# Retuning the filler matmuls that keep TensorE busy in the attention loop and before the last quarter's routing

A Trainium2 kernel in raw Bass, reviewed for correctness before it was run.

## The reference

~~~python
import numpy as np
import jax
import jax.numpy as jnp
def _softmax(x, axis=-1):
    return jax.nn.softmax(x, axis=axis)
def _gelu(x):
    return jax.nn.gelu(x, approximate=True)
def _silu(x):
    return jax.nn.silu(x)
def _sigmoid(x):
    return jax.nn.sigmoid(x)
def _layernorm(x, axis=-1, eps=1e-05):
    m = jnp.mean(x, axis=axis, keepdims=True)
    v = jnp.var(x, axis=axis, keepdims=True)
    return (x - m) / jnp.sqrt(v + eps)
def _scatter_add(tgt, idx, src, axis=0):
    return tgt.at[idx].add(src)
def _segment_sum(src, seg, n):
    return jax.ops.segment_sum(src, seg, n)
kernel_name = 'mk_vit_tower_postln_d1_tok_img512_r4_b3beee'
def setup_inputs(seed: int=0):
    np.random.seed(seed)
    _w = jnp.asarray
    def _rec_inputs():
        import jax
        import jax.numpy as jnp
        _rk = jax.random.key(seed)
        x = 7.57192e-06 + 1.00007 * jax.random.normal(jax.random.fold_in(_rk, 1), (128, 64, 64, 3), jnp.float32)
        return x
    x = _rec_inputs()
    def _L0_tok_setup():
        import jax, jax.numpy as jnp
        import numpy as np
        B, H, W, C = (64, 224, 224, 3)
        P, D = (16, 128)
        LN_EPS = 0.001
        def _shift4(x):
            pad = lambda a, spec: jnp.pad(a, spec)
            right = pad(x[:, :, :-1, :], ((0, 0), (0, 0), (1, 0), (0, 0)))
            left = pad(x[:, :, 1:, :], ((0, 0), (0, 0), (0, 1), (0, 0)))
            down = pad(x[:, :-1, :, :], ((0, 0), (1, 0), (0, 0), (0, 0)))
            up = pad(x[:, 1:, :, :], ((0, 0), (0, 1), (0, 0), (0, 0)))
            return [right, left, down, up]
        key = jax.random.key(seed)
        k0, k1, k2 = jax.random.split(key, 3)
        x = jax.random.normal(k0, (B, H, W, C), jnp.float32)
        conv_w = jax.random.normal(k1, (P, P, 5 * C, D), jnp.float32) * 0.02
        conv_b = jnp.zeros((D,), jnp.float32)
        gamma = jnp.ones((D,), jnp.float32)
        beta = jnp.zeros((D,), jnp.float32)
        dense_w = jax.random.normal(k2, (D, D), jnp.float32) * 0.02
        dense_b = jnp.zeros((D,), jnp.float32)
        return {'x': x, 'conv_w': conv_w, 'conv_b': conv_b, 'gamma': gamma, 'beta': beta, 'dense_w': dense_w, 'dense_b': dense_b}
    _L0_tok_all = _L0_tok_setup()
    _L0_tok_in = {k: v for k, v in _L0_tok_all.items() if k in ('conv_w', 'conv_b', 'gamma', 'beta', 'dense_w', 'dense_b')}
    del _L0_tok_all
    def _L0_attn_setup():
        import jax, jax.numpy as jnp
        import numpy as np
        B, L, D, H = (2, 1024, 128, 8)
        DK = D // H
        SCALE = 1.0 / float(np.sqrt(DK))
        key = jax.random.key(seed)
        k1, k2, k3 = jax.random.split(key, 3)
        x = jax.random.normal(k1, (B, L, D), dtype=jnp.float32)
        w_qkv = jax.random.normal(k2, (3 * D, D), dtype=jnp.float32) * 0.02
        w_o = jax.random.normal(k3, (D, D), dtype=jnp.float32) * 0.02
        return {'x': x, 'w_qkv': w_qkv, 'w_o': w_o}
    _L0_attn_all = _L0_attn_setup()
    _L0_attn_in = {k: v for k, v in _L0_attn_all.items() if k in ('w_qkv', 'w_o')}
    del _L0_attn_all
    def _L0_ffn_setup():
        import jax, jax.numpy as jnp
        import numpy as np
        G = 4
        EPG = 4
        E = 16
        KG = 2
        K = 2
        GTP = 0.9
        TP = 0.9
        SCALE = 1.0 / float(np.sqrt(G))
        def _routing_weights(xf, Wr, br, Wgate, bgate):
            N = xf.shape[0]
            gp = jax.nn.softmax(xf @ Wr + br, axis=-1)
            order = jnp.argsort(-gp, axis=-1)
            sp_k = jnp.take_along_axis(gp, order, axis=-1)[:, :KG]
            idx_k = order[:, :KG]
            act = jnp.cumsum(sp_k, axis=-1) <= GTP
            act = act.at[:, 0].set(True)
            mp = sp_k * act
            rn = mp / (jnp.sum(mp, axis=-1, keepdims=True) + 1e-09)
            w_group = jnp.zeros((N, G), xf.dtype).at[jnp.arange(N)[:, None], idx_k].set(rn)
            ep = jax.nn.softmax(jnp.einsum('nd,gde->nge', xf, Wgate) + bgate, axis=-1)
            eorder = jnp.argsort(-ep, axis=-1)
            esp = jnp.take_along_axis(ep, eorder, axis=-1)[:, :, :K]
            eidx = eorder[:, :, :K]
            eact = jnp.cumsum(esp, axis=-1) <= TP
            eact = eact.at[:, :, 0].set(True)
            emp = esp * eact
            ern = emp / (jnp.sum(emp, axis=-1, keepdims=True) + 1e-09)
            w_exp = jnp.zeros((N, G, EPG), xf.dtype).at[jnp.arange(N)[:, None, None], jnp.arange(G)[None, :, None], eidx].set(ern)
            return (w_group[:, :, None] * w_exp * SCALE).reshape(N, E)
        key = jax.random.key(seed)
        ks = jax.random.split(key, 6)
        B, T, D, H = (2, 256, 128, 512)
        x = jax.random.normal(ks[0], (B, T, D), jnp.float32)
        Wr = jax.random.normal(ks[1], (D, G), jnp.float32) * 0.02
        br = jnp.zeros((G,), jnp.float32)
        Wgate = jax.random.normal(ks[2], (G, D, EPG), jnp.float32) * 0.02
        bgate = jnp.zeros((G, EPG), jnp.float32)
        W1 = jax.random.normal(ks[3], (E, D, H), jnp.float32) * 0.02
        W3 = jax.random.normal(ks[4], (E, D, H), jnp.float32) * 0.02
        W2 = jax.random.normal(ks[5], (E, H, D), jnp.float32) * 0.02
        return {'x': x, 'Wr': Wr, 'br': br, 'Wgate': Wgate, 'bgate': bgate, 'W1': W1, 'W3': W3, 'W2': W2}
    _L0_ffn_all = _L0_ffn_setup()
    _L0_ffn_in = {k: v for k, v in _L0_ffn_all.items() if k in ('Wr', 'br', 'Wgate', 'bgate', 'W1', 'W3', 'W2')}
    del _L0_ffn_all
    return {'x': x, 'L0_tok_conv_w': _L0_tok_in['conv_w'], 'L0_tok_conv_b': _L0_tok_in['conv_b'], 'L0_tok_gamma': _L0_tok_in['gamma'], 'L0_tok_beta': _L0_tok_in['beta'], 'L0_tok_dense_w': _L0_tok_in['dense_w'], 'L0_tok_dense_b': _L0_tok_in['dense_b'], 'L0_attn_w_qkv': _L0_attn_in['w_qkv'], 'L0_attn_w_o': _L0_attn_in['w_o'], 'L0_ffn_Wr': _L0_ffn_in['Wr'], 'L0_ffn_br': _L0_ffn_in['br'], 'L0_ffn_Wgate': _L0_ffn_in['Wgate'], 'L0_ffn_bgate': _L0_ffn_in['bgate'], 'L0_ffn_W1': _L0_ffn_in['W1'], 'L0_ffn_W3': _L0_ffn_in['W3'], 'L0_ffn_W2': _L0_ffn_in['W2']}
def reference(x, L0_tok_conv_w, L0_tok_conv_b, L0_tok_gamma, L0_tok_beta, L0_tok_dense_w, L0_tok_dense_b, L0_attn_w_qkv, L0_attn_w_o, L0_ffn_Wr, L0_ffn_br, L0_ffn_Wgate, L0_ffn_bgate, L0_ffn_W1, L0_ffn_W3, L0_ffn_W2):
    import jax
    import jax.numpy as jnp
    def _L0_tok_ref(x, conv_w, conv_b, gamma, beta, dense_w, dense_b):
        import jax, jax.numpy as jnp
        import numpy as np
        B, H, W, C = (64, 224, 224, 3)
        P, D = (16, 128)
        LN_EPS = 0.001
        def _shift4(x):
            pad = lambda a, spec: jnp.pad(a, spec)
            right = pad(x[:, :, :-1, :], ((0, 0), (0, 0), (1, 0), (0, 0)))
            left = pad(x[:, :, 1:, :], ((0, 0), (0, 0), (0, 1), (0, 0)))
            down = pad(x[:, :-1, :, :], ((0, 0), (1, 0), (0, 0), (0, 0)))
            up = pad(x[:, 1:, :, :], ((0, 0), (0, 1), (0, 0), (0, 0)))
            return [right, left, down, up]
        xs = jnp.concatenate([x, *_shift4(x)], axis=-1)
        y = jax.lax.conv_general_dilated(xs, conv_w, window_strides=(P, P), padding='VALID', dimension_numbers=('NHWC', 'HWIO', 'NHWC')) + conv_b
        y = y.reshape(y.shape[0], -1, D)
        mu = jnp.mean(y, axis=-1, keepdims=True)
        var = jnp.mean(jnp.square(y - mu), axis=-1, keepdims=True)
        y = (y - mu) * jax.lax.rsqrt(var + LN_EPS) * gamma + beta
        return y @ dense_w + dense_b
    def _L0_attn_ref(x, w_qkv, w_o):
        import jax, jax.numpy as jnp
        import numpy as np
        B, L, D, H = (2, 1024, 128, 8)
        DK = D // H
        SCALE = 1.0 / float(np.sqrt(DK))
        b, l, d = x.shape
        qkv = (x @ w_qkv.T).reshape(b, l, 3, H, DK).transpose(2, 0, 3, 1, 4)
        q, k, v = (qkv[0], qkv[1], qkv[2])
        scores = jnp.einsum('bhld,bhmd->bhlm', q, k) * SCALE
        attn = jax.nn.softmax(scores, axis=-1)
        ctx = jnp.einsum('bhlm,bhmd->bhld', attn, v)
        ctx = ctx.transpose(0, 2, 1, 3).reshape(b, l, d)
        return ctx @ w_o.T
    def _L0_ffn_ref(x, Wr, br, Wgate, bgate, W1, W3, W2):
        import jax, jax.numpy as jnp
        import numpy as np
        G = 4
        EPG = 4
        E = 16
        KG = 2
        K = 2
        GTP = 0.9
        TP = 0.9
        SCALE = 1.0 / float(np.sqrt(G))
        def _routing_weights(xf, Wr, br, Wgate, bgate):
            N = xf.shape[0]
            gp = jax.nn.softmax(xf @ Wr + br, axis=-1)
            order = jnp.argsort(-gp, axis=-1)
            sp_k = jnp.take_along_axis(gp, order, axis=-1)[:, :KG]
            idx_k = order[:, :KG]
            act = jnp.cumsum(sp_k, axis=-1) <= GTP
            act = act.at[:, 0].set(True)
            mp = sp_k * act
            rn = mp / (jnp.sum(mp, axis=-1, keepdims=True) + 1e-09)
            w_group = jnp.zeros((N, G), xf.dtype).at[jnp.arange(N)[:, None], idx_k].set(rn)
            ep = jax.nn.softmax(jnp.einsum('nd,gde->nge', xf, Wgate) + bgate, axis=-1)
            eorder = jnp.argsort(-ep, axis=-1)
            esp = jnp.take_along_axis(ep, eorder, axis=-1)[:, :, :K]
            eidx = eorder[:, :, :K]
            eact = jnp.cumsum(esp, axis=-1) <= TP
            eact = eact.at[:, :, 0].set(True)
            emp = esp * eact
            ern = emp / (jnp.sum(emp, axis=-1, keepdims=True) + 1e-09)
            w_exp = jnp.zeros((N, G, EPG), xf.dtype).at[jnp.arange(N)[:, None, None], jnp.arange(G)[None, :, None], eidx].set(ern)
            return (w_group[:, :, None] * w_exp * SCALE).reshape(N, E)
        B, T, D = x.shape
        xf = x.reshape(-1, D)
        tw = _routing_weights(xf, Wr, br, Wgate, bgate)
        out = jnp.zeros_like(xf)
        for e in range(E):
            h = jax.nn.silu(xf @ W1[e]) * (xf @ W3[e])
            out = out + tw[:, e:e + 1] * (h @ W2[e])
        return out.reshape(B, T, D)
    h = _L0_tok_ref(x, L0_tok_conv_w, L0_tok_conv_b, L0_tok_gamma, L0_tok_beta, L0_tok_dense_w, L0_tok_dense_b)
    h = _layernorm(h + _L0_attn_ref(h, L0_attn_w_qkv, L0_attn_w_o), axis=-1)
    h = _layernorm(h + _L0_ffn_ref(h, L0_ffn_Wr, L0_ffn_br, L0_ffn_Wgate, L0_ffn_bgate, L0_ffn_W1, L0_ffn_W3, L0_ffn_W2), axis=-1)
    return h
_drawn_inputs = setup_inputs
def setup_inputs(seed=0):
    import zlib
    import numpy as np
    out = dict(_drawn_inputs(seed))
    spreads = {'L0_tok_conv_b': (0.0, 0.1),
     'L0_tok_gamma': (1.0, 0.2),
     'L0_tok_beta': (0.0, 0.1),
     'L0_tok_dense_b': (0.0, 0.1),
     'L0_ffn_br': (0.0, 0.8),
     'L0_ffn_bgate': (0.0, 0.8)}
    factors = {'L0_attn_w_qkv': 2.738,
     'L0_ffn_Wr': 8.0,
     'L0_ffn_Wgate': 8.0,
     'L0_ffn_W1': 8.0,
     'L0_ffn_W3': 8.0,
     'L0_ffn_W2': 8.0}
    for name, (base, spread) in spreads.items():
        noise = np.random.default_rng([zlib.crc32(name.encode()), seed]).standard_normal(out[name].shape)
        drawn = base * np.exp(spread * noise) if base else spread * noise
        out[name] = jnp.asarray(drawn.astype(out[name].dtype))
    for name, factor in factors.items():
        out[name] = (out[name] * factor).astype(out[name].dtype)
    return out
~~~

## The kernel before

This version passed the check below.

Parts that the change does not touch are left out, as marked.

~~~python
from contextlib import ExitStack
import concourse.bass as bass
from concourse import mybir
ALU = mybir.AluOpType
ACT = mybir.ActivationFunctionType
AX = mybir.AxisListType
F32 = mybir.dt.float32
I32 = mybir.dt.int32
U32 = mybir.dt.uint32
P = 128
D = 128
TOKENS = 2048
QT = 512
NQ = TOKENS // QT
TPQ = QT // P
IMG = 16
IPQ = QT // IMG
HEADS = 8
DK = D // HEADS
SCALE = DK ** -0.5
NB = IPQ // 4
G = 4
EPG = 4
E = G * EPG
GR = G + 1
HID = 512
HC = HID // P
TILES = TOKENS // P
CH = 8
RIM = 96
CAP = TOKENS + P
DUMMY = E * CAP
ROWS = DUMMY + 4 * P
META = E + 1
ROW = D + META
WEXP = 2 * HID + HC * D
MAXT = P
K = 4
SKIP = 4 * ROWS
TOK_EPS = 1e-3
LN_EPS = 1e-5
def build_program(nc, xmain, xrim, taps, wrim, conv_b, gamma, beta, dense_w, dense_b, wqkv_t,
# ... lines 43 to 46 left out
    with ctx:
        def sb(name, shape, dt=F32):
            return ctx.enter_context(nc.sbuf_tensor(name, shape, dt))
        def sem(name):
            return ctx.enter_context(nc.semaphore(name))
        bank = [ctx.enter_context(nc.psum_tensor(f"bank{i}", [P, 512], F32)) for i in range(8)]
        NORM, QB = bank[0], bank[0]
        CONV = [bank[0], bank[2], bank[0], bank[0]]
        TOKM, ATT = bank[1], bank[1]
        VT, CTX = bank[2:4], bank[2:4]
        SC, KB, VB = bank[4:6], bank[4], bank[5]
        PT, X1T, CNT = bank[6], bank[6], bank[6]
        H0T, LG, CTXT = bank[7], bank[7], bank[7]
        ident = sb("ident", [P, P])
# ... lines 61 to 108 left out
        R = TPQ * GR
# ... lines 110 to 247 left out
        def _(sp):
# ... lines 249 to 320 left out
            H = TILES // 2
# ... lines 322 to 389 left out
        def _(ac):
# ... lines 391 to 416 left out
            def x1_turned_out(q):
                ac.wait_ge(x1t_ps, q + 1)
                ac.activation(x1T[:, :], X1T[:, :], ACT.Copy).then_inc(x1t_ok, 1)
            def normed(q):
                ac.wait_ge(ynt_ok, q + 1)
                ac.activation(yT[:, q % 2, :], NORM[:, :], ACT.Identity, bias=bet[:, 0:1],
                              scale=gam[:, 0:1]).then_inc(yt_ok, 1)
            def embedded(q):
# ... lines 425 to 455 left out
            for q in range(NQ):
                values(q, (0, 1))
                if q:
                    attention_normed(q - 1, range(TPQ))
                else:
                    values(q, (2, 3))
                ac.wait_ge(sh_ok, q + 1)
# ... lines 463 to 522 left out
        def _(dve):
# ... lines 524 to 569 left out
            NH = NB * HEADS // 2
# ... lines 571 to 736 left out
            dve.wait_ge(dve_s, c[0])
            nc.vector.tensor_copy(tmp4[:, 2:3], tile_no[:, :]).then_inc(table_ok, 1)
            npairs = dve.value_load(pairs[0:1, 0:1], min_val=1, max_val=40)
            def put_xt(i, s):
                dve.wait_ge(xt_ps, i + 1)
                nc.vector.tensor_copy(xT[:, s, :], bank[7][:, 0:P]).then_inc(xt_ok, 1)
            def gated(i, s):
                dve.wait_ge(act_ok, i + 1)
                nc.vector.tensor_tensor(gu[:, s, :, :].rearrange("p c t -> p (c t)"), act[:, s, :],
                                        bank[2 * s + 1][:, :], ALU.mult).then_inc(gu_ok, 1)
            put_xt(0, 0)
            put_xt(1, 1)
            gated(0, 0)
            dve.wait_ge(up_ps, 1)
            put_xt(2, 0)
            gated(1, 1)
            nc.vector.memset(tmp4[:, 3:4], 0.0).then_inc(yw_ok, 1)
            with dve.Fori(0, npairs) as j:
                for s in range(2):
                    i = j * 2 + (s + 1)
                    p_ = 1 - s
                    dve.wait_ge(up_ps, i + 1)
                    put_xt(i + 2, p_)
                    dve.wait_ge(gut_ps, i)
                    gated(i + 1, s)
                    e = dve.value_load(expert_row[0:1, bass.ds(j * 2 + s, 1)], min_val=0, max_val=E - 1)
                    dve.wait_ge(y_ps, i)
                    dve.wait_ge(added[s], j * 16 + 16)
                    nc.vector.tensor_copy(ids[:, s:s + 1], meta[:, bass.ds((j * 2 + s) * META + E, 1)].bitcast(I32)
                                          ).then_inc(ids_ok, 1)
                    dve.wait_ge(ids_ok, i)
                    nc.vector.tensor_scalar(yw[:, s, :], bank[6][:, 0:D],
                                            meta[:, bass.ds((j * 2 + s) * META + e, 1)], None,
                                            ALU.mult).then_inc(yw_ok, 1)
            H = TILES // 2
            for h in range(2):
                dve.wait_ge(sums_in[h], 32)
                a0, a1 = acc[:, 0, h * H:(h + 1) * H, :], acc[:, 1, h * H:(h + 1) * H, :]
                step(nc.vector.tensor_tensor(a0, a0, a1, ALU.add))
                settled()
                stats(lambda t: acc[:, 0, h * H + t, :], st6b, mvb, H)
                r = rstdb[:, h * H:(h + 1) * H]
                rsqrt(r, mvb[:, :, 1], LN_EPS, H)
                nc.vector.scalar_tensor_tensor(out=shift[:, h * H:(h + 1) * H], in0=mvb[:, :, 0], scalar=-1.0,
                                               in1=r, op0=ALU.mult, op1=ALU.mult).then_inc(shift_ok, 1)
                for t in range(H // 2):
                    i = h * H + t
                    last = nc.vector.tensor_scalar(acc[:, 0, i, :], acc[:, 0, i, :], mvb[:, t, 0:1],
                                                   rstdb[:, i:i + 1], ALU.subtract, ALU.mult)
                last.then_inc(fin_ok, 1)
        @block.tensor
        def _(pe):
            T = nc.tensor
            pe.wait_ge(wconv_ok, 1)
            def conv(q):
                s = q % 2
                pe.wait_ge(x_in[s], 32 * (q // 2 + 1))
                if q == 2:
                    pe.wait_ge(q_ok, 1)
                for ch in range(CH):
                    k = P if ch < 6 else RIM
                    last = T.matmul(CONV[q][:, :], wconv[0:k, ch, :], xcol[0:k, s, ch, :],
                                    start=(ch == 0), stop=(ch == CH - 1))
                last.then_inc(conv_ok, 1)
            def transposes(dst, src):
                for t in range(TPQ):
                    last = T.transpose(dst[:, t * P:(t + 1) * P], src(t), ident[:, :])
                return last
            tile = lambda a: (lambda t: a[:, t * P:(t + 1) * P])
            of_image = lambda a, i: a[:, :, :].rearrange("p h t -> p (h t)")[:, i:HEADS * QT:IPQ]
            held = ident[:, :].rearrange("p (c m) -> p c m", m=2 * IMG)[:, :, 0:IMG]
            b3 = lambda a: a.rearrange("p (c m) -> p c m", m=IMG)
            def keep_clock(dst, n):
                for _ in range(n):
                    T.matmul(dst[:, :], ident[:, :], wqkv[:, 0:3 * D], start=True, stop=True)
            def tokens_out(q):
                pe.wait_ge(yct_ok, q + 1)
                if q > 1:
                    pe.wait_ge(res_ok, q - 1)
                transposes(TOKM, lambda t: ycT[:, q % 2, t * P:(t + 1) * P]).then_inc(ytok_ok, 1)
            def norm_back(q):
                pe.wait_ge(yn_ok, q + 1)
                if q:
                    pe.wait_ge(yct_ok, min(q + 2, NQ))
                transposes(NORM, lambda t: yn[:, t, :]).then_inc(ynt_ok, 1)
            def dense(q):
                pe.wait_ge(yt_ok, q + 1)
                if q > 1:
                    pe.wait_ge(lsh_ok, q - 1)
                T.matmul(H0T[:, :], dw[:, :], yT[:, q % 2, :], start=True, stop=True).then_inc(h0t_ps, 1)
            def keys(q):
                pe.wait_ge(h0t_ok, q + 1)
                T.matmul(KB[:, :], wqkv[:, D:2 * D], h0T[:, :], start=True, stop=True).then_inc(k_ps, 1)
            def values(q):
                T.matmul(VB[:, :], wqkv[:, 2 * D:3 * D], h0T[:, :], start=True, stop=True).then_inc(v_ps, 1)
            def queries(q):
                if q == 1:
                    pe.wait_ge(yct_ok, NQ)
                T.matmul(QB[:, :], wqkv[:, 0:D], h0T[:, :], start=True, stop=True).then_inc(q_ps, 1)
            def scores(q):
                pe.wait_ge(kblk_in, 128 * (q + 1))
                pe.wait_ge(q_ok, q + 1)
                pe.wait_ge(v_ok, q + 1)
                pe.wait_ge(zeros, 4)
                for i in range(IPQ):
                    j, c = i // 4, i % 4
                    last = T.matmul(SC[j // 4][32 * c:32 * c + 32, (j % 4) * P:(j % 4 + 1) * P],
                                    qT[:, i * IMG:i * IMG + 32], kblk[:, :, i * IMG:(i + 1) * IMG],
                                    start=True, stop=True)
                last.then_inc(sc_ps, 1)
            def value_fills(q, fills):
                for f in fills:
                    if f == 0:
                        pe.wait_ge(vblk_in, 128 * (q + 1))
                    if f >= 2:
                        pe.wait_ge(vt_act, 8 * q + f - 1)
                    for i in range(4 * f, 4 * f + 4):
                        last = T.transpose(VT[f % 2][:, (i % 4) * D:(i % 4 + 1) * D],
                                           of_image(vblkT, i), ident[:, :])
                    last.then_inc(vt_ps, 1)
            def probs_back(q):
                pe.wait_ge(pn_ok, q + 1)
                for j in range(NB):
                    last = T.matmul(b3(PT[:, j * 64:(j + 1) * 64]),
                                    sc[:, j * HEADS:(j + 1) * HEADS, :].rearrange("p h m -> p (h m)"), held,
                                    start=True, stop=True)
                last.then_inc(pt_ps, 1)
            def context(q):
                pe.wait_ge(pt_ok, q + 1)
                pe.wait_ge(vt_act, 8 * q + 8)
                for i in range(IPQ):
                    j, c = i // 4, i % 4
                    last = T.matmul(CTX[j // 4][32 * c:32 * c + 32, (j % 4) * P:(j % 4 + 1) * P],
                                    pT[:, i * IMG:i * IMG + 32], vblk[:, i, :], start=True, stop=True)
                    if i % 16 == 15:
                        last.then_inc(ctx_ps, 1)
            def context_back(q):
                if q:
                    pe.wait_ge(lsh_ok, q)
                for j in range(NB):
                    pe.wait_ge(ctx_act, 2 * q + j // 4 + 1)
                    last = T.matmul(b3(CTXT[:, j * 64:(j + 1) * 64]), ctxs[:, j, :], held,
                                    start=True, stop=True)
                last.then_inc(ctxt_ps, 1)
            def attention_out(q):
                pe.wait_ge(ctx_ok, q + 1)
                pe.wait_ge(yn_ok, min(q + 2, NQ))
                for t in range(TPQ):
                    T.matmul(ATT[:, t * P:(t + 1) * P], yT[:, q % 2, t * P:(t + 1) * P], dw[:, :],
                             start=True, stop=False)
                    last = T.matmul(ATT[:, t * P:(t + 1) * P], ctxT[:, t * P:(t + 1) * P], wo[:, :],
                                    start=False, stop=True)
                last.then_inc(att_ps, 1)
            def x1_turned(q):
                pe.wait_ge(x1_ok, q + 1)
                if q == NQ - 1:
                    pe.wait_ge(x1_dve, 1)
                if q:
                    pe.wait_ge(idx_ok, q)
                transposes(X1T, lambda t: x1[:, q * TPQ + t, :]).then_inc(x1t_ps, 1)
            def router(q):
                pe.wait_ge(x1t_ok, q + 1)
                for t in range(TPQ):
                    last = T.matmul(LG[:, t * GR * 4:(t + 1) * GR * 4], x1T[:, t * P:(t + 1) * P], wr[:, :],
                                    start=True, stop=True)
                last.then_inc(lg_ps, 1)
            def counts(q):
                pe.wait_ge(sel_ok, q + 1)
                pe.wait_ge(ident_ok, 7)
                selv = sel[:, :, :].rearrange("p t e -> p (t e)")
                T.matmul(CNT[:, 0:64], before[:, :], selv, start=True, stop=False)
                for k in range(1, TPQ):
                    T.matmul(CNT[:, k * E:64], ones[:, :], selv[:, 0:64 - k * E], start=False, stop=(k == TPQ - 1))
                for t in range(TPQ):
                    last = T.matmul(CNT[:, 64:80], ones[:, :], sel[:, t, :], start=(t == 0), stop=(t == TPQ - 1))
                last.then_inc(count_ps, 1)
            conv(0)
            pe.wait_ge(ident_ok, 1)
            tokens_out(0)
            conv(1)
            pe.wait_ge(dma_c, 160)
            norm_back(0)
            tokens_out(1)
            dense(0)
            keys(0)
            values(0)
            queries(0)
            conv(2)
            for q in range(NQ):
                if q and q + 1 < NQ:
                    tokens_out(q + 1)
                scores(q)
                value_fills(q, (0, 1, 2, 3))
                if q:
                    x1_turned(q - 1)
                value_fills(q, (4, 5))
                if q:
                    router(q - 1)
                value_fills(q, (6, 7))
                if q + 1 < NQ:
                    keep_clock(NORM[:, 0:3 * D], 4 if q else 0)
                    norm_back(q + 1)
                    dense(q + 1)
                if q == 0:
                    conv(3)
                if q == NQ - 1:
                    keep_clock(PT[:, 0:3 * D], 5)
                probs_back(q)
                if q + 1 < NQ:
                    keys(q + 1)
                context(q)
                if q + 1 < NQ:
                    values(q + 1)
                context_back(q)
                if q + 1 < NQ:
                    queries(q + 1)
                if q:
                    counts(q - 1)
                attention_out(q)
            keep_clock(X1T[:, 0:3 * D], 0)
            x1_turned(NQ - 1)
            router(NQ - 1)
            counts(NQ - 1)
            pe.wait_ge(tcol_ok, 1)
            T.matmul(CNT[0:1, 0:P], tcol[:, 2:3], ident[:, :], start=True, stop=True)
            T.matmul(CNT[0:1, P:2 * P], tcol[:, 3:4], ident[:, :], start=True, stop=True).then_inc(trow_ps, 1)
            pe.wait_ge(table_ok, 1)
            pe.wait_ge(w_in, 16 * E)
            npairs = pe.value_load(pairs[0:1, 0:1], min_val=1, max_val=40)
            def x_transpose(i, s, loads):
                pe.wait_ge(xtile_in[s], loads)
                T.transpose(bank[7][:, 0:P], xin[:, s, :], ident[:, :]).then_inc(xt_ps, 1)
            def up(i, s):
                e = pe.value_load(expert_row[0:1, bass.ds(i, 1)], min_val=0, max_val=E - 1)
                pe.wait_ge(xt_ok, i + 1)
                T.matmul(bank[2 * s][:, :], xT[:, s, :], wall[:, bass.ds(e * WEXP, HID)], start=True, stop=True)
                T.matmul(bank[2 * s + 1][:, :], xT[:, s, :], wall[:, bass.ds(e * WEXP + HID, HID)],
                         start=True, stop=True).then_inc(up_ps, 1)
            def hidden_transpose(i, s):
                pe.wait_ge(gu_ok, i + 1)
                for c4 in range(HC):
                    last = T.transpose(bank[4 + s][:, c4 * P:(c4 + 1) * P], gu[:, s, c4, :], ident[:, :])
                last.then_inc(gut_ps, 1)
            def down(i, s):
                e = pe.value_load(expert_row[0:1, bass.ds(i, 1)], min_val=0, max_val=E - 1)
                pe.wait_ge(gut_ok, i + 1)
                for c4 in range(HC):
                    last = T.matmul(bank[6][:, 0:D], guT[:, s, c4, :],
                                    wall[:, bass.ds(e * WEXP + 2 * HID + c4 * D, D)],
                                    start=(c4 == 0), stop=(c4 == HC - 1))
                last.then_inc(y_ps, 1)
            x_transpose(0, 0, 32)
            pe.wait_ge(xt_ok, 1)
            x_transpose(1, 1, 32)
            up(0, 0)
            up(1, 1)
            pe.wait_ge(xt_ok, 2)
            x_transpose(2, 0, 64)
            hidden_transpose(0, 0)
            with pe.Fori(0, npairs) as j:
                for s in range(2):
                    i = j * 2 + (s + 1)
                    pe.wait_ge(gu_ok, i)
                    up(i + 1, s)
                    pe.wait_ge(xt_ok, i + 2)
                    x_transpose(i + 2, 1 - s, j * 32 + 64 + 32 * s)
                    hidden_transpose(i, 1 - s)
                    pe.wait_ge(yw_ok, i)
                    down(i - 1, s)
def host_layout(x, conv_w):
    import numpy as np
    x = np.asarray(x)
    w = np.asarray(conv_w)
    B = x.shape[0]
    S = 16
    xp = np.zeros((B, 66, 66, 3), x.dtype)
    xp[:, 1:65, 1:65] = x
    main = x.reshape(B, 4, S, 4, S, 3).transpose(2, 4, 5, 0, 1, 3).reshape(6, P, NQ, QT)
    main = np.ascontiguousarray(main.transpose(2, 1, 0, 3))
    cols = np.stack([xp[:, 1:65, 0:64:S], xp[:, 1:65, 17:66:S]])
    cols = cols.reshape(2, B, 4, S, 4, 3).transpose(0, 3, 5, 1, 2, 4).reshape(RIM, NQ, QT)
    rows = np.stack([xp[:, 0:64:S, 1:65], xp[:, 17:66:S, 1:65]])
    rows = rows.reshape(2, B, 4, 4, S, 3).transpose(0, 4, 5, 1, 2, 3).reshape(RIM, NQ, QT)
    rim = np.ascontiguousarray(np.stack([cols, rows]).transpose(2, 1, 0, 3))
    c, r, l, d, u = (w[:, :, 3 * i:3 * i + 3] for i in range(5))
    t = np.zeros((5, S, S, 3, D), w.dtype)
    t[0] = c
    t[1][:, :-1] = r[:, 1:]
    t[2][:, 1:] = l[:, :-1]
    t[3][:-1] = d[1:]
    t[4][1:] = u[:-1]
    taps = np.ascontiguousarray(t.reshape(5, 6, P, D).transpose(2, 0, 1, 3))
    wrim = np.stack([np.stack([r[:, 0], l[:, S - 1]]).reshape(RIM, D),
                     np.stack([d[0], u[S - 1]]).reshape(RIM, D)])
    return main, rim, taps, np.ascontiguousarray(wrim.transpose(1, 0, 2))
def kernel(**inputs):
    import numpy as np
    import concourse.bacc as bacc
    from concourse.bass_utils import run_bass_kernel_spmd
    g = {k: np.asarray(v) for k, v in inputs.items()}
    main, rim, taps, wrim = host_layout(g["x"], g["L0_tok_conv_w"])
    wroute = np.concatenate([g["L0_ffn_Wr"], g["L0_ffn_Wgate"].transpose(1, 0, 2).reshape(D, 16)], axis=1)
    broute = np.concatenate([g["L0_ffn_br"], g["L0_ffn_bgate"].reshape(16)])
    arrays = {
        "xmain": main, "xrim": rim, "taps": taps, "wrim": wrim,
        "conv_b": g["L0_tok_conv_b"], "gamma": g["L0_tok_gamma"], "beta": g["L0_tok_beta"],
        "dense_w": g["L0_tok_dense_w"], "dense_b": g["L0_tok_dense_b"],
        "wqkv_t": g["L0_attn_w_qkv"].T, "wo_t": g["L0_attn_w_o"].T,
        "wroute": wroute, "broute": broute,
        "wexp": np.concatenate([g["L0_ffn_W1"], g["L0_ffn_W3"],
                                g["L0_ffn_W2"].reshape(E, HC, P, D).transpose(0, 2, 1, 3).reshape(E, P, HC * D)],
                               axis=2),
    }
    arrays = {k: np.ascontiguousarray(v) for k, v in arrays.items()}
    nc = bacc.Bacc("TRN2", target_bir_lowering=False, num_devices=1)
    args = [nc.dram_tensor(f"in_{k}", v.shape, mybir.dt.from_np(v.dtype), kind="ExternalInput").ap()
            for k, v in arrays.items()]
    args.append(nc.dram_tensor("lists", (ROWS, ROW), F32, kind="Internal").ap())
    for name in ("sums_even", "sums_odd"):
        args.append(nc.dram_tensor(name, (TOKENS + P, D), F32, kind="Internal").ap())
    out = nc.dram_tensor("out", (P, TILES, D), F32, kind="ExternalOutput").ap()
    build_program(nc, *args, out)
    r = run_bass_kernel_spmd(nc, [{f"in_{k}": v for k, v in arrays.items()}], core_ids=[0])
    got = r.results[0]["out"]
    return np.ascontiguousarray(got.transpose(1, 0, 2)).reshape(NQ * IPQ, IMG, D)
~~~

## The change

The kernel issues throw-away matmuls through `keep_clock` so that TensorE does not fall back to its slow clock while it waits for other engines. This version rebalances them. Each of the middle quarters gets three fillers instead of four in the `NORM` bank. Two fillers now go into the `X1T` bank after the last `attention_out`, to cover the wait for the last normalised rows before they are transposed and routed.

~~~diff
--- before.py
+++ after.py
@@ -933,9 +933,9 @@
                 if q:
                     router(q - 1)
                 value_fills(q, (6, 7))
                 if q + 1 < NQ:
-                    keep_clock(NORM[:, 0:3 * D], 4 if q else 0)
+                    keep_clock(NORM[:, 0:3 * D], 3 if q else 0)
                     norm_back(q + 1)
                     dense(q + 1)
                 if q == 0:
                     conv(3)
@@ -952,9 +952,9 @@
                     queries(q + 1)
                 if q:
                     counts(q - 1)
                 attention_out(q)
-            keep_clock(X1T[:, 0:3 * D], 0)
+            keep_clock(X1T[:, 0:3 * D], 2)
             x1_turned(NQ - 1)
             router(NQ - 1)
             counts(NQ - 1)
             pe.wait_ge(tcol_ok, 1)
~~~

## The check

The check is the build for the chip, then a run in the instruction-level simulator with its race detector on. The run must end, and the outputs must be finite and agree with the reference within bounds. The ways it can end:

A. it passes
B. a data race: two accesses to the same memory (SBUF, PSUM or DRAM) that nothing orders, a PSUM bank conflict among them
C. a semaphore race: a wait that different increments can meet, or an increment or clear that is not ordered with a wait and can change what the wait sees
D. deadlock or hang: instructions wait on each other for ever, whether the build finds the cycle, the simulator stops, or the run times out
E. NaN or inf turns up in an output or on the way
F. wrong values: finite, but they differ from the reference by more than the check allows
G. a read of memory that was never written or still holds another tile's data, or an access out of bounds
H. the build refuses the kernel: no space, an operand or instruction that the hardware rules do not allow, or a check of the builder such as low-precision accumulation
I. the chip stops the program with an error

## The review, before the run

The change only alters how many filler matmuls run. `keep_clock` has no `wait_ge` and no `then_inc`, so every semaphore count stays as it was. What can break is the content of a bank that a filler overwrites.

**NORM fillers, four to three (bank 0).** They run at q = 1 and q = 2, since `if q + 1 < NQ` excludes q = 3 and `if q else 0` excludes q = 0.
- The earlier content of bank 0 is `QB` from `queries(q)`. `scores(q)` already waited `pe.wait_ge(q_ok, q + 1)`, so that read is over.
- The conv(3) output was released before `queries(1)` by `pe.wait_ge(yct_ok, NQ)`.
- `norm_back(q + 1)` follows on the same engine and overwrites the fillers.
- Fewer fillers remove writes and add none. Safe.

**PT fillers at q = 3 (bank 6), unchanged.** They follow `router(2)`, which waits `x1t_ok` for 3, so ScalarE has read X1T. `x1_turned(2)` waited `idx_ok` for 2, so counts 0 and 1 are consumed. Safe.

**X1T fillers, zero to two (bank 6).** This call emitted nothing before, so these two writes are new. `PT, X1T, CNT = bank[6], bank[6], bank[6]`, and a filler writes columns 0:384 of all 128 partitions. PE order in the last trip is:

1. `probs_back(3)` writes PT. `context(3)` waits `pt_ok` for 4, so PT has been read.
2. `context_back(3)` writes bank 7.
3. `counts(2)` writes CNT columns 0:80 of bank 6 and increments `count_ps` to 3.
4. `attention_out(3)` waits `ctx_ok` for 4 and `yn_ok` for min(5, 4) = 4, and writes bank 1.
5. The two new fillers write bank 6 columns 0:384.
6. `x1_turned(3)` waits `x1_ok` 4, `x1_dve` 1 and `idx_ok` 3, then writes bank 6.

The guard for the readers of counts(2) is `if q: pe.wait_ge(idx_ok, q)` in step 6, with q = 3. The fillers run ahead of it. The highest `idx_ok` value PE has seen by then is 2, from `x1_turned(2)`, which covers counts 0 and 1 only.

The remaining question is whether `ctx_ok` 4 implies that counts(2) was read. It signals that CTXT from `context_back(3)` has been evacuated, and PE issues that before `counts(2)`. An engine that copies CTXT first and then consumes CNT gives no such order, and a copy on ScalarE gives none either. A VectorE program that takes the counts of q-1 before the context copy of q would close it. That order would hold attention_out behind the index work, so it is unlikely. The VectorE lines are not shown, which is the main uncertainty. `yn_ok` 4 belongs to a token norm completed earlier and does not help.

In time, eight fp32 matmuls of `attention_out(3)` separate the counts from the fillers, so the read may well finish first. A detector that follows semaphore order does not accept that as ordering. The Trainium skill's PSUM page also treats a TensorE write and a VectorE access on one bank and quadrant as a collision, even at different columns.

**Other checks.**
- Shape: 384 fp32 columns fit one 512-column bank. `ident` and `wqkv[:, 0:3 * D]` are the operands of the other fillers and are loaded long before.
- Accumulation: fillers use `start=True, stop=True`. The counts(2) group is closed, and later `counts(3)` starts its own groups.
- After the fillers, `x1_turned(3)` writes all 512 columns before ScalarE reads X1T, so no filler data reaches the result by that path.
- Deadlock: no wait was added. Numerics are unchanged if the ordering holds.

The place that deserves the least trust is `keep_clock(X1T[:, 0:3 * D], 2)`, which sits before the `idx_ok` wait inside `x1_turned(NQ - 1)`.

Chances: A 0.29, B 0.64, C 0.01, D 0.01, E 0.01, F 0.02, G 0.01, H 0.005, I 0.005.

Forecast: B

## The result

The version failed with a data race.

~~~text
PsumBankConflict: PSUM bank conflict (core 0): DVE READ(bank6) and the earlier PE WRITE(bank6) both use PSUM bank 6, partitions 0-31, and nothing orders them: the earlier instruction is PE instruction #620 and engine DVE is only synchronized with PE instructions through #611. Two engines may not access one 2048-byte PSUM bank within the same 32-partition quadrant at the same time, reads included and whether or not their bytes overlap (here partitions 0-127 on PE and 0-127 on DVE): the bank is one single-ported RAM per partition and the hardware does not arbitrate. On trn2 the NEFF runs to completion and NRT reports TRAINIUM_NC_ERROR_TYPE_PSUM_COLLISION (NRT_EXEC_COMPLETED_WITH_ERR, code 1004), a colliding read can return corrupted data and a colliding Activation or DVE write is mostly dropped; measured for every pairing of a PE write, an Activation read or write and a DVE read or write in one block, clean across quadrants and across banks. Order the two with a semaphore wait, or put them on different banks. (neuron-cc's scheduler fences such pairs, in a pass concourse does not run; Tile serializes the accesses to each PSUM bank.)
Prior Instruction I-2592 :  PE Matmult out=[dt.float32@bank6_set:[[512, 128], [1, 384]]] in=[dt.float32@wqkv_set:[[384, 128], [1, 384]], dt.float32@ident_set:[[128, 128], [1, 128]]] start_tensor_calc=True stop_tensor_calc=True tile_size=(128, 128) tile_position=(0, 0) 
Current Instruction I-1463 : DVE TensorTensor wait:S[count_ps]>=3 out=[dt.float32@pos_set:[[64, 128], [1, 64]]] in=[dt.float32@bank6_set:[[512, 128], [1, 64]], dt.float32@base_set+32:[[80, 128], [0, 4], [1, 16]]] op=AluOpType.add  update:S[dve_s]++1
~~~

## The repair

A later version passed the same check. Against the failing version:

~~~diff
--- before.py
+++ after.py
@@ -800,21 +800,21 @@
                 last.then_inc(conv_ok, 1)
             def transposes(dst, src):
                 for t in range(TPQ):
                     last = T.transpose(dst[:, t * P:(t + 1) * P], src(t), ident[:, :])
                 return last
             tile = lambda a: (lambda t: a[:, t * P:(t + 1) * P])
             of_image = lambda a, i: a[:, :, :].rearrange("p h t -> p (h t)")[:, i:HEADS * QT:IPQ]
             held = ident[:, :].rearrange("p (c m) -> p c m", m=2 * IMG)[:, :, 0:IMG]
             b3 = lambda a: a.rearrange("p (c m) -> p c m", m=IMG)
-            def keep_clock(dst, n):
+            def keep_clock(n):
                 for _ in range(n):
-                    T.matmul(dst[:, :], ident[:, :], wqkv[:, 0:3 * D], start=True, stop=True)
+                    T.matmul(bank[0][:, 0:3 * D], ident[:, :], wqkv[:, :], start=True, stop=True)
             def tokens_out(q):
                 pe.wait_ge(yct_ok, q + 1)
                 if q > 1:
                     pe.wait_ge(res_ok, q - 1)
                 transposes(TOKM, lambda t: ycT[:, q % 2, t * P:(t + 1) * P]).then_inc(ytok_ok, 1)
             def norm_back(q):
                 pe.wait_ge(yn_ok, q + 1)
                 if q:
                     pe.wait_ge(yct_ok, min(q + 2, NQ))
@@ -922,47 +922,51 @@
             values(0)
             queries(0)
             conv(2)
             for q in range(NQ):
                 if q and q + 1 < NQ:
                     tokens_out(q + 1)
                 scores(q)
                 value_fills(q, (0, 1, 2, 3))
                 if q:
+                    keep_clock(0)
                     x1_turned(q - 1)
                 value_fills(q, (4, 5))
                 if q:
                     router(q - 1)
                 value_fills(q, (6, 7))
+                if q:
+                    keep_clock(3 if q + 1 < NQ else 5)
                 if q + 1 < NQ:
-                    keep_clock(NORM[:, 0:3 * D], 3 if q else 0)
                     norm_back(q + 1)
                     dense(q + 1)
                 if q == 0:
                     conv(3)
-                if q == NQ - 1:
-                    keep_clock(PT[:, 0:3 * D], 5)
                 probs_back(q)
                 if q + 1 < NQ:
                     keys(q + 1)
                 context(q)
                 if q + 1 < NQ:
                     values(q + 1)
+                if q + 1 == NQ:
+                    keep_clock(1)
                 context_back(q)
                 if q + 1 < NQ:
                     queries(q + 1)
                 if q:
                     counts(q - 1)
                 attention_out(q)
-            keep_clock(X1T[:, 0:3 * D], 2)
+            keep_clock(8)
             x1_turned(NQ - 1)
             router(NQ - 1)
+            keep_clock(8)
             counts(NQ - 1)
+            keep_clock(3)
             pe.wait_ge(tcol_ok, 1)
             T.matmul(CNT[0:1, 0:P], tcol[:, 2:3], ident[:, :], start=True, stop=True)
             T.matmul(CNT[0:1, P:2 * P], tcol[:, 3:4], ident[:, :], start=True, stop=True).then_inc(trow_ps, 1)
             pe.wait_ge(table_ok, 1)
             pe.wait_ge(w_in, 16 * E)
             npairs = pe.value_load(pairs[0:1, 0:1], min_val=1, max_val=40)
             def x_transpose(i, s, loads):
                 pe.wait_ge(xtile_in[s], loads)
                 T.transpose(bank[7][:, 0:P], xin[:, s, :], ident[:, :]).then_inc(xt_ps, 1)
@@ -979,18 +983,19 @@
                 last.then_inc(gut_ps, 1)
             def down(i, s):
                 e = pe.value_load(expert_row[0:1, bass.ds(i, 1)], min_val=0, max_val=E - 1)
                 pe.wait_ge(gut_ok, i + 1)
                 for c4 in range(HC):
                     last = T.matmul(bank[6][:, 0:D], guT[:, s, c4, :],
                                     wall[:, bass.ds(e * WEXP + 2 * HID + c4 * D, D)],
                                     start=(c4 == 0), stop=(c4 == HC - 1))
                 last.then_inc(y_ps, 1)
+            keep_clock(0)
             x_transpose(0, 0, 32)
             pe.wait_ge(xt_ok, 1)
             x_transpose(1, 1, 32)
             up(0, 0)
             up(1, 1)
             pe.wait_ge(xt_ok, 2)
             x_transpose(2, 0, 64)
             hidden_transpose(0, 0)
             with pe.Fori(0, npairs) as j:
~~~

## Which parts matter

Each of these was run through the same check:

- only the part of the repair at lines 942 to 943 (from `if q == NQ - 1:`) of the failing version: failed with a data race, as before
- the repair without its part at lines 931 to 931 (from `x1_turned(q - 1)`) of the failing version: passed the check
- the repair without its part at lines 950 to 950 (from `context_back(q)`) of the failing version: passed the check

## Why

**The fault.** The line is `keep_clock(X1T[:, 0:3 * D], 2)`. Before the change its count was 0, so it emitted nothing. `PT, X1T, CNT = bank[6], bank[6], bank[6]` puts the filler target and the token counts in one PSUM bank. `keep_clock` contains no wait.

TensorE's order in the last trip, q = 3, is:

1. `counts(q - 1)` is `counts(2)`. It writes columns 0:80 of bank 6 and increments `count_ps`. Calls at q = 1, 2 and 3 make this the third increment.
2. `attention_out(3)` waits for `ctx_ok` and `yn_ok`, then issues two matmuls for each of four tiles, eight in all, into bank 1.
3. The two new fillers write columns 0:384 of bank 6.
4. `x1_turned(NQ - 1)` waits `pe.wait_ge(idx_ok, q)` with q = 3, and only then writes bank 6.

The wait in step 4 guards bank 6 against the readers of `counts(2)`, and the fillers run before it. TensorE's last wait on `idx_ok` before them is for 2, in `x1_turned(2)`. The waits in `attention_out(3)` did not supply the order either: the fillers come after both, and the tool still finds nothing that orders the pair.

The message fits this count. The DVE instruction carries `wait:S[count_ps]>=3` and reads columns 0:64 of bank 6 to form `pos_set`. That wait synchronises VectorE with TensorE through #611. If #611 is the last matmul of `counts(2)` and stand-alone waits take no number, eight matmuls are #612 to #619 and the first filler is #620.

The operands `wqkv_set` and `ident_set` with 384 columns identify a filler. The five `PT` fillers have the same operands and bank, but they precede `counts(2)` on TensorE, so `count_ps` at 3 already covers them. That leaves the two new matmuls.

**The repair.** `keep_clock` now always writes `bank[0][:, 0:3 * D]`, and the call after the loop becomes `keep_clock(8)`. This removes the fault, since no filler touches bank 6 any more. Bank 0 is free there: its last use in the loop, fillers aside, is `queries(3)`, issued at q = 2, and `scores(3)` waits `pe.wait_ge(q_ok, q + 1)` for 4 before going on. `norm_back` and `conv` are not called after that, and `up(0, 0)` later writes the bank from TensorE itself. The accesses are separated, so this is a cure and not a silenced check.

**What has nothing to do with it.**
- Removing only the `PT` fillers (lines 942 to 943) failed as before, so they are not the cause.
- The added `keep_clock(0)` before `x1_turned(q - 1)` emits nothing, and the repair passed without it.
- The added `keep_clock(1)` before `context_back(q)` is not needed; the repair passed without it.
- The count of three at q = 1 and 2 is kept by the repair, so lowering it from four was not the fault.
- `wqkv[:, :]` names the same 384 columns as `wqkv[:, 0:3 * D]`.
- The other new fillers, after `router(NQ - 1)` and `counts(NQ - 1)`, come later than the conflict.

A smaller repair would be `keep_clock(NORM[:, 0:3 * D], 2)` at the failing call (not run). Putting `pe.wait_ge(idx_ok, NQ - 1)` before the two fillers should also work, at the price of idling TensorE during part of the gap they were to fill (not run).

**Not settled.** The lines that read the counts and raise `idx_ok` are left out, so the exact point of release is inferred from the wait in `x1_turned`. The message reports one conflict and no outputs, so what the outputs would have been is unknown.

## On a chip

Yes, it can do harm: the Trainium skill's PSUM page says a TensorE write and a VectorE read on one bank and quadrant at once raise `PSUM_COLLISION` (status 1004), and that colliding reads return wrong data. From the code, a filler that lands wholly before the read also replaces columns 0:64, so VectorE would form `pos` from filler products instead of counts. Whether the accesses meet on a given run depends on timing that nothing shown settles.

## The review in hindsight

The forecast was right. The deciding step was listing TensorE's order in the last trip and setting it against the guard: "The fillers run ahead of it", with "The highest `idx_ok` value PE has seen by then is 2". The review then tested the main other route to safety, whether `ctx_ok` at 4 implies that the counts were read, and found no printed line that closes it. The tool agrees that nothing orders the pair.

It also cleared the `PT` fillers correctly, and the run that removed only them failed as before. Its count of eight matmuls between the counts and the fillers matches the gap from #611 to #620.

One guess is not borne out by the message: "so the read may well finish first". The tool lists the PE write as the prior instruction and the DVE read as the current one. The review did not rest its forecast on that guess.

## What to carry to other kernels

A throw-away matmul is still a write to a PSUM bank, so give it the check any PSUM write gets: who last wrote that bank, who still reads it, and which wait already passed on TensorE proves the read is over. Raising a count from 0 creates accesses that the run with 0 did not test. Look for the wait that protects the bank in the next real writer; a filler placed ahead of that call runs without it. When choosing another bank for a filler, check that a wait for its last reader has already passed on TensorE, that nothing in it is still needed, and that no accumulation group is open there; the repair moved its fillers to bank 0, whose last reader had been waited for.
